# First full raw-Bass version of the layer: Fourier-feature linear attention, post-LayerNorm and top-2 mixture of experts, with hand-written semaphores on five engines

A Trainium2 kernel in raw Bass, reviewed for correctness before it was run.

## The reference

~~~python
import numpy as np
import jax
import jax.numpy as jnp
def _softmax(x, axis=-1):
    return jax.nn.softmax(x, axis=axis)
def _gelu(x):
    return jax.nn.gelu(x, approximate=True)
def _silu(x):
    return jax.nn.silu(x)
def _sigmoid(x):
    return jax.nn.sigmoid(x)
def _layernorm(x, axis=-1, eps=1e-05):
    m = jnp.mean(x, axis=axis, keepdims=True)
    v = jnp.var(x, axis=axis, keepdims=True)
    return (x - m) / jnp.sqrt(v + eps)
def _scatter_add(tgt, idx, src, axis=0):
    return tgt.at[idx].add(src)
def _segment_sum(src, seg, n):
    return jax.ops.segment_sum(src, seg, n)
kernel_name = 'mk_seq_postln_d1_jaxref_r8_811099'
def setup_inputs(seed: int=0):
    np.random.seed(seed)
    _w = jnp.asarray
    def _L0_attn_setup():
        import jax, jax.numpy as jnp
        import numpy as np
        import math
        D_MODEL = 128
        N_HEAD = 16
        D_HEAD = D_MODEL // N_HEAD
        D_KMAP = 128
        B, L = (4, 512)
        def _fourier_kernel(x, proj_mat):
            p = jnp.einsum('blhd,dm->blhm', x, proj_mat) / math.sqrt(D_HEAD)
            return jnp.concatenate([jnp.cos(p), jnp.sin(p)], axis=-1) / math.sqrt(D_KMAP)
        key = jax.random.key(seed)
        ks = jax.random.split(key, 10)
        s = 1.0 / math.sqrt(D_MODEL)
        inp = {'x': jax.random.normal(ks[0], (B, L, D_MODEL), dtype=jnp.float32), 'proj_mat': jax.random.normal(ks[1], (D_HEAD, D_KMAP), dtype=jnp.float32), 'Wq': jax.random.uniform(ks[2], (D_MODEL, D_MODEL), minval=-s, maxval=s), 'bq': jax.random.uniform(ks[3], (D_MODEL,), minval=-s, maxval=s), 'Wk': jax.random.uniform(ks[4], (D_MODEL, D_MODEL), minval=-s, maxval=s), 'bk': jax.random.uniform(ks[5], (D_MODEL,), minval=-s, maxval=s), 'Wv': jax.random.uniform(ks[6], (D_MODEL, D_MODEL), minval=-s, maxval=s), 'bv': jax.random.uniform(ks[7], (D_MODEL,), minval=-s, maxval=s), 'Wo': jax.random.uniform(ks[8], (D_MODEL, D_MODEL), minval=-s, maxval=s), 'bo': jax.random.uniform(ks[9], (D_MODEL,), minval=-s, maxval=s)}
        return inp
    _L0_attn_in = _L0_attn_setup()
    def _L0_ffn_setup():
        import jax, jax.numpy as jnp
        import numpy as np
        B, S, D = (4, 256, 128)
        EXP = 4
        H = EXP * D
        E = 8
        TOP_K = 2
        key = jax.random.key(seed)
        ks = jax.random.split(key, 8)
        scale1 = 1.0 / np.sqrt(D)
        scale2 = 1.0 / np.sqrt(H)
        x = jax.random.normal(ks[0], (B, S, D), dtype=jnp.float32)
        W1 = jax.random.uniform(ks[1], (E, D, H), jnp.float32, -scale1, scale1)
        b1 = jax.random.uniform(ks[2], (E, H), jnp.float32, -scale1, scale1)
        W2 = jax.random.uniform(ks[3], (E, H, D), jnp.float32, -scale2, scale2)
        b2 = jax.random.uniform(ks[4], (E, D), jnp.float32, -scale2, scale2)
        Wr = jax.random.uniform(ks[5], (D, E), jnp.float32, -scale1, scale1)
        br = jax.random.uniform(ks[6], (E,), jnp.float32, -scale1, scale1)
        return {'input_emb': x, 'W1': W1, 'b1': b1, 'W2': W2, 'b2': b2, 'Wr': Wr, 'br': br}
    _L0_ffn_in = _L0_ffn_setup()
    _d = {'L0_attn_x': _L0_attn_in['x'], 'L0_attn_proj_mat': _L0_attn_in['proj_mat'], 'L0_attn_Wq': _L0_attn_in['Wq'], 'L0_attn_bq': _L0_attn_in['bq'], 'L0_attn_Wk': _L0_attn_in['Wk'], 'L0_attn_bk': _L0_attn_in['bk'], 'L0_attn_Wv': _L0_attn_in['Wv'], 'L0_attn_bv': _L0_attn_in['bv'], 'L0_attn_Wo': _L0_attn_in['Wo'], 'L0_attn_bo': _L0_attn_in['bo'], 'L0_ffn_W1': _L0_ffn_in['W1'], 'L0_ffn_b1': _L0_ffn_in['b1'], 'L0_ffn_W2': _L0_ffn_in['W2'], 'L0_ffn_b2': _L0_ffn_in['b2'], 'L0_ffn_Wr': _L0_ffn_in['Wr'], 'L0_ffn_br': _L0_ffn_in['br']}
    _x0 = _d['L0_attn_x']
    _d['L0_attn_x'] = jax.random.normal(jax.random.fold_in(jax.random.key(seed), 1), (8, 512, 128), dtype=_x0.dtype)
    del _x0
    return _d
def reference(L0_attn_x, L0_attn_proj_mat, L0_attn_Wq, L0_attn_bq, L0_attn_Wk, L0_attn_bk, L0_attn_Wv, L0_attn_bv, L0_attn_Wo, L0_attn_bo, L0_ffn_W1, L0_ffn_b1, L0_ffn_W2, L0_ffn_b2, L0_ffn_Wr, L0_ffn_br):
    def _L0_attn_ref(x, proj_mat, Wq, bq, Wk, bk, Wv, bv, Wo, bo):
        import jax, jax.numpy as jnp
        import numpy as np
        import math
        D_MODEL = 128
        N_HEAD = 16
        D_HEAD = D_MODEL // N_HEAD
        D_KMAP = 128
        B, L = (4, 512)
        def _fourier_kernel(x, proj_mat):
            p = jnp.einsum('blhd,dm->blhm', x, proj_mat) / math.sqrt(D_HEAD)
            return jnp.concatenate([jnp.cos(p), jnp.sin(p)], axis=-1) / math.sqrt(D_KMAP)
        Bv, Lv, _ = x.shape
        q = (x @ Wq.T + bq).reshape(Bv, Lv, N_HEAD, D_HEAD)
        k = (x @ Wk.T + bk).reshape(Bv, Lv, N_HEAD, D_HEAD)
        v = (x @ Wv.T + bv).reshape(Bv, Lv, N_HEAD, D_HEAD)
        q_prime = _fourier_kernel(q, proj_mat)
        k_prime = _fourier_kernel(k, proj_mat)
        kv = jnp.einsum('blhm,blhd->bhmd', k_prime, v)
        out = jnp.einsum('blhm,bhmd->blhd', q_prime, kv)
        out = out.reshape(Bv, Lv, D_MODEL)
        return out @ Wo.T + bo
    def _L0_ffn_ref(input_emb, W1, b1, W2, b2, Wr, br):
        import jax, jax.numpy as jnp
        import numpy as np
        B, S, D = (4, 256, 128)
        EXP = 4
        H = EXP * D
        E = 8
        TOP_K = 2
        logits = jnp.einsum('bsd,de->bse', input_emb, Wr) + br
        route_w = jax.nn.softmax(logits, axis=-1)
        _, topk_idx = jax.lax.top_k(route_w, TOP_K)
        mask = jax.nn.one_hot(topk_idx, E, dtype=route_w.dtype).sum(-2)
        routed = route_w * mask
        routed = routed / routed.sum(axis=-1, keepdims=True)
        h = jax.nn.relu(jnp.einsum('bsd,edh->ebsh', input_emb, W1) + b1[:, None, None, :])
        expert_out = jnp.einsum('ebsh,ehd->ebsd', h, W2) + b2[:, None, None, :]
        return jnp.einsum('bse,ebsd->bsd', routed, expert_out)
    x = L0_attn_x
    x = _layernorm(x + _L0_attn_ref(x, L0_attn_proj_mat, L0_attn_Wq, L0_attn_bq, L0_attn_Wk, L0_attn_bk, L0_attn_Wv, L0_attn_bv, L0_attn_Wo, L0_attn_bo), axis=-1)
    x = _layernorm(x + _L0_ffn_ref(x, L0_ffn_W1, L0_ffn_b1, L0_ffn_W2, L0_ffn_b2, L0_ffn_Wr, L0_ffn_br), axis=-1)
    return x
_drawn_inputs = setup_inputs
def setup_inputs(seed=0):
    import zlib
    import numpy as np
    out = dict(_drawn_inputs(seed))
    spreads = {}
    factors = {'L0_attn_bq': 3.339,
     'L0_attn_bk': 2.935,
     'L0_attn_bo': 7.401,
     'L0_ffn_b1': 3.505,
     'L0_ffn_b2': 3.053}
    for name, (base, spread) in spreads.items():
        noise = np.random.default_rng([zlib.crc32(name.encode()), seed]).standard_normal(out[name].shape)
        drawn = base * np.exp(spread * noise) if base else spread * noise
        out[name] = jnp.asarray(drawn.astype(out[name].dtype))
    for name, factor in factors.items():
        out[name] = (out[name] * factor).astype(out[name].dtype)
    return out
~~~

## The kernel

A first version; none has passed the check yet.

The kernel runs the whole layer over eight batches in one program. It projects q and k, splits them into three bf16 parts, and bounces the parts through DRAM so that one 72-row bf16 matmul yields near-fp32 angles in turns. It subtracts the rounded turns in PSUM with an f16 negative identity and takes two Sin activations per unit, using cos = 1 − 2·sin² for the cosine half. The kv, output and Wo products share two PSUM banks and are interleaved with a 16-unit pipeline over three two-bank angle slots. The expert phase then reuses the feature ring for its W1 weights and activations, and hand-overs are ordered by counted semaphores.

~~~python
import math
from contextlib import ExitStack
import concourse.bass as bass
from concourse import mybir
F32 = mybir.dt.float32
BF16 = mybir.dt.bfloat16
F16 = mybir.dt.float16
ALU = mybir.AluOpType
ACT = mybir.ActivationFunctionType
AX = mybir.AxisListType
P = 128
BATCH, LEN = 8, 512
LT = LEN // P
TILES = BATCH * LT
HEADS, DH = 16, 8
HG = 4
G = HEADS // HG
PADH = P // G
FEAT = 128
SPL = 3
STK = SPL * SPL * DH
EXP, HID, HT = 8, 512, 4
UNITS = 16
UC = 1024
CHUNK = 2 * UC
RING = 4
N_LOADS = 9 + SPL * SPL + 2 * LT
N_WLOADS = BATCH + 6
N_SETUP = 9
RT_LOGITS = 14
SLOT = [0, 1, 2] * 5 + [1]
POOL_SQ = (1, 4, 6, 9, 12, 14)
TURN = 1.0 / (2.0 * math.pi * math.sqrt(DH))
MAGIC = 12582912.0
TWO_PI = 6.2831850051879883
EPS = 1e-5
KV_SCALE = 1.0 / FEAT
BIG = 1e37
def slot_prev(u):
    for d in range(1, UNITS + 1):
        if SLOT[(u - d) % UNITS] == SLOT[u]:
            return d
def before(u, pool):
    return sum((x in POOL_SQ) == pool for x in range(u))
def build(nc, x, proj, Wq, bq, Wk, bk, Wv, bv, Wo, bo, W1, b1, W2, b2, Wr, br,
          c_ident, c_negi, c_mask, c_rank, out):
    parts_dram = nc.dram_tensor("parts_dram", [BATCH, 2, SPL, P, LEN], BF16).ap()
    x_rows = x.rearrange("b (t p) d -> b p t d", p=P)
    out_rows = out.rearrange("b (t p) d -> b p t d", p=P)
    ctx = ExitStack()
    with ctx:
        def sb(name, shape, dt=F32):
            return ctx.enter_context(nc.sbuf_tensor(name, shape, dt))
        def sem(name):
            return ctx.enter_context(nc.semaphore(name))
        ident = sb("ident", [P, P])
        negi = sb("negi", [P, P], F16)
        mask = sb("mask", [STK, SPL])
        ones = sb("ones", [P, 2])
        w_raw = sb("w_raw", [P, 4, P])
        wo_pad = sb("wo_pad", [P, HG, G, PADH])
        wT = sb("wT", [P, 3, P])
        woT = sb("woT", [P, HG, P])
        bqk = sb("bqk", [P, 2])
        bqk_t = sb("bqk_t", [P, 2])
        bv_raw = sb("bv_raw", [P, LT, P])
        bv_bc = sb("bv_bc", [P, LT, P])
        bo_bc = sb("bo_bc", [P, LT, P])
        pr = sb("pr", [STK, 3, FEAT])
        prb = sb("prb", [STK, 3, FEAT], BF16)
        proj_stk = sb("proj_stk", [STK, FEAT], BF16)
        w2_s = sb("w2_s", [P, EXP, HT, P])
        wr_s = sb("wr_s", [P, EXP])
        br_bc = sb("br_bc", [P, EXP])
        rank = sb("rank", [P, EXP])
        b1_raw = sb("b1_raw", [EXP * HT, P])
        b1_s = sb("b1_s", [P, EXP * HT])
        b2_s = sb("b2_s", [EXP, P])
        eps_t = sb("eps_t", [P, LT])
        half_t = sb("half_t", [P, LT])
        x_all = sb("x_all", [P, TILES, P])
        x_in = sb("x_in", [P, LT, P])
        xT = sb("xT", [P, LEN])
        qk_f = sb("qk_f", [P, 2, LEN])
        parts = sb("parts", [P, 2, SPL, LEN], BF16)
        stk = sb("stk", [STK, 2, HG, G, LEN], BF16)
        v_pad = sb("v_pad", [P, LT * HEADS, PADH])
        turns = sb("turns", [P, 2, UC], F16)
        feats = sb("feats", [P, RING, 2, CHUNK])
        kvT = sb("kvT", [P, 2, FEAT])
        c_sum = sb("c_sum", [P, HG])
        v_sum = sb("v_sum", [P, 1])
        kv = sb("kv", [P, 2, P])
        outT = sb("outT", [P, HG, LEN])
        y = sb("y", [P, LT, P])
        stats = sb("stats", [P, LT, 6])
        mv = sb("mv", [P, LT, 2])
        rstd = sb("rstd", [P, LT])
        fflat = feats[:, :, :, :].rearrange("p a b c -> p (a b c)")
        w1_s = fflat[:, 0:4096].rearrange("p (e h) -> p e h", e=EXP)
        xnT = fflat[:, 4096:8192]
        hT = fflat[:, 8192:8192 + 2 * 4 * 512].rearrange("p (r j n) -> p r j n", r=2, j=HT)
        rt = fflat[:, 12288:12288 + 8 * 256].rearrange("p (k t e) -> p k t e", k=8, t=TILES)
        small = fflat[:, 14336:14336 + 8 * 32].rearrange("p (k t) -> p k t", k=8)
        gT = fflat[0:EXP, 14848:14848 + LEN]
        gates = rt[:, 4, :, :]
        g_now = sb("g_now", [P, LT, EXP])
        d_top, w_exp = small[:, 3:5, :], small[:, 5:7, :]
        ang = ctx.enter_context(nc.psum_tensor("ang", [P, 3, UC], F32))
        misc = ctx.enter_context(nc.psum_tensor("misc", [P, 2, 512], F32))
        h_bank = [ang[:, i // 2, (i % 2) * 512:(i % 2) * 512 + 512] for i in range(HT)]
        e_bank = [ang[:, 2, i * 512:(i + 1) * 512] for i in range(2)]
        s = {n: sem(n) for n in (
            "loads", "raw_T", "raw_ev", "pad_ok", "setup", "xin_in", "angles", "rounded", "reduced", "sines",
            "sq_v", "sq_p", "xT_mm", "xT_ev", "q_mm", "q_ev", "k_mm", "k_ev", "v_mm", "v_ev",
            "kvT_mm", "kvT_ev", "kv_mm", "kv_ev", "csum", "out_mm", "out_ev", "wo_mm", "y_ok", "bo_ok",
            "ln_stat", "ln_aggr", "ln_eps", "ln_pow", "xn_ok", "split", "parts_out", "moe_in", "xnT_mm", "xnT_ev",
            "lg_mm", "b1_ok", "rt", "rt_exp", "gates_ok", "h_mm", "h_act", "h_dve", "e_mm", "e_free", "e_sum",
            "gT_mm", "gT_ev", "gb_mm", "gb_ok", "done_out", "fin_ok", "wload", "vsum", "v_zero",
        )}
        stk_in = [[sem(f"stk_in{side}{g}") for g in range(HG)] for side in range(2)]
        block = ctx.enter_context(nc.Block())
        def wait(eng, name, per, b, off):
            sm = s[name] if isinstance(name, str) else name
            if isinstance(b, int):
                if per * b + off > 0:
                    eng.wait_ge(sm, per * b + off)
            else:
                eng.wait_ge(sm, b * per + off)
        def hold(eng, name, per, b, off, started):
            if not isinstance(b, int):
                eng.wait_ge(s[started], 1)
            wait(eng, name, per, b, off)
        def sequences(eng, body):
            body(0)
            with eng.Fori(1, BATCH - 1) as b:
                body(b)
            body(BATCH - 1)
        @block.sync
        def _(sp):
            n = 0
            sp.dma_start(x_in[:, :, :], x_rows[0]).then_inc(s["xin_in"], 16)
            for dst, src in (
                (ident[:, :], c_ident), (w_raw[:, 0, :], Wk), (w_raw[:, 1, :], Wq), (w_raw[:, 2, :], Wv),
                (w_raw[:, 3, :], Wo), (bqk[:, 0:1], bk.rearrange("(p o) -> p o", o=1)),
                (bqk[:, 1:2], bq.rearrange("(p o) -> p o", o=1)),
                (negi[:, :], c_negi), (mask[:, :], c_mask),
            ):
                sp.dma_start(dst, src).then_inc(s["loads"], 16)
                n += 1
            for r in range(SPL * SPL):
                sp.dma_start(pr[r * DH:(r + 1) * DH, 0, :], proj).then_inc(s["loads"], 16)
                n += 1
            for t in range(LT):
                sp.dma_start(bv_raw[:, t, :], bv.partition_broadcast(P)).then_inc(s["loads"], 16)
                sp.dma_start(bo_bc[:, t, :], bo.partition_broadcast(P)).then_inc(s["loads"], 16)
                n += 2
            assert n == N_LOADS
            def stack(b):
                def write(side):
                    hold(sp, "split", 8, b, 4 * side + 4, "xin_in")
                    dst = parts_dram[b, side].rearrange("i r n -> r i n")
                    sp.dma_start(dst, parts[:, side, :, :]).then_inc(s["parts_out"], 16)
                    hold(sp, "parts_out", 32, b, 16 * side + 16, "xin_in")
                def read(side, hg):
                    hold(sp, "angles", UNITS, b, 4 * hg + 2 * side + 2 - UNITS, "xin_in")
                    for i in range(SPL):
                        src = parts_dram[b, side, i, hg * 32:hg * 32 + 32, :].rearrange("(g d) n -> d g n", g=G)
                        for j in range(SPL):
                            r = (i * SPL + j) * DH
                            sp.dma_start(stk[r:r + DH, side, hg, :, :], src).then_inc(stk_in[side][hg], 16)
                write(0)
                read(0, 0)
                write(1)
                read(1, 0)
                for hg in range(1, HG):
                    read(0, hg)
                    read(1, hg)
            def load_x(b):
                hold(sp, "xT_mm", 1, b, 0, "xin_in")
                sp.dma_start(x_in[:, :, :], x_rows[b]).then_inc(s["xin_in"], 16)
            stack(0)
            load_x(1)
            for t in range(BATCH):
                sp.dma_start(x_all[:, t * LT:(t + 1) * LT, :], x_rows[t]).then_inc(s["wload"], 16)
            sp.dma_start(w2_s[:, :, :, :], W2.rearrange("e (j p) d -> p e j d", p=P)).then_inc(s["wload"], 16)
            sp.dma_start(wr_s[:, :], Wr).then_inc(s["wload"], 16)
            sp.dma_start(br_bc[:, :], br.partition_broadcast(P)).then_inc(s["wload"], 16)
            sp.dma_start(rank[:, :], c_rank.partition_broadcast(P)).then_inc(s["wload"], 16)
            sp.dma_start(b1_raw[:, :], b1.rearrange("e (j p) -> (e j) p", p=P)).then_inc(s["wload"], 16)
            sp.dma_start(b2_s[:, :], b2).then_inc(s["wload"], 16)
            stack(1)
            load_x(2)
            with sp.Fori(2, BATCH - 1) as b:
                stack(b)
                load_x(b + 1)
            stack(BATCH - 1)
            wait(sp, "out_mm", HG, BATCH - 1, HG)
            wait(sp, "kvT_mm", HG, BATCH - 1, HG)
            sp.dma_start(w1_s, W1.rearrange("e d h -> d e h")).then_inc(s["moe_in"], 16)
            with sp.Fori(0, BATCH) as b:
                hold(sp, "fin_ok", 1, b, 1, "xin_in")
                sp.dma_start(out_rows[b], x_all[:, bass.ds(b * LT, LT), :]).then_inc(s["done_out"], 16)
            sp.wait_ge(s["done_out"], 16 * BATCH)
        @block.tensor
        def _(pe):
            pe.wait_ge(s["loads"], 16 * N_LOADS)
            for i in range(3):
                mm = pe.transpose(misc[:, 0, i * P:(i + 1) * P], w_raw[:, i, :], ident[:, :])
            mm.then_inc(s["raw_T"], 1)
            pe.wait_ge(s["pad_ok"], 2)
            for i in range(HG):
                mm = pe.transpose(misc[:, 1, i * P:(i + 1) * P],
                                  wo_pad[:, i, :, :].rearrange("p g w -> p (g w)"), ident[:, :])
            mm.then_inc(s["raw_T"], 1)
            def x_T(b):
                wait(pe, "xin_in", 16, b, 16)
                if isinstance(b, int) and b == 0:
                    pe.wait_ge(s["raw_ev"], 2)
                else:
                    wait(pe, "v_ev", 1, b, 0)
                for t in range(LT):
                    mm = pe.transpose(misc[:, 0, t * P:(t + 1) * P], x_in[:, t, :], ident[:, :])
                mm.then_inc(s["xT_mm"], 1)
            def project(side, bank, free, b):
                name = "kq"[side]
                wait(pe, "xT_ev", 1, b, 1)
                if free:
                    wait(pe, *free)
                pe.matmul(misc[:, bank, :], wT[:, side, :], xT[:, :], start=True, stop=True)\
                    .then_inc(s[name + "_mm"], 1)
            x_T(0)
            project(0, 1, None, 0)
            project(1, 0, None, 0)
            def angles(b, u):
                c, half = u // 2, u % 2
                hg, side = c // 2, c % 2
                if half == 0:
                    wait(pe, stk_in[side][hg], 16 * SPL * SPL, b, 16 * SPL * SPL)
                wait(pe, "sines", UNITS, b, u - slot_prev(u) + 1)
                a = ang[:, SLOT[u], :]
                if side == 0:
                    for t in range(2):
                        for g in range(G):
                            at = (t * G + g) * FEAT
                            tok = (2 * half + t) * P
                            mm = pe.matmul(a[:, at:at + FEAT], stk[:, 0, hg, g, tok:tok + P], proj_stk[:, :],
                                           start=(g == 0), stop=False, skip_group_check=True)
                else:
                    for t in range(2):
                        mm = pe.matmul(a[:, t * 512:(t + 1) * 512], proj_stk[:, :],
                                       stk[:, 1, hg, 2 * half + t, :], start=True, stop=False,
                                       skip_group_check=True)
                mm.then_inc(s["angles"], 1)
            def reduce_turns(b, u):
                wait(pe, "rounded", UNITS, b, u + 1)
                for t in range(2):
                    mm = pe.matmul(ang[:, SLOT[u % UNITS], t * 512:(t + 1) * 512], negi[:, :],
                                   turns[:, u % 2, t * 512:(t + 1) * 512], start=False, stop=True,
                                   skip_group_check=True)
                mm.then_inc(s["reduced"], 1)
            def squared(b, u):
                wait(pe, "sq_v", UNITS - len(POOL_SQ), b, before(u + 1, False))
                wait(pe, "sq_p", len(POOL_SQ), b, before(u + 1, True))
            def kv_product(b, hg, free):
                c = 2 * hg
                squared(b, 2 * c + 1)
                wait(pe, "v_ev", 1, b, 1)
                wait(pe, *free)
                f = feats[:, c % RING, :, :]
                for t in range(LT):
                    for g in range(G):
                        at = (t * G + g) * FEAT
                        o = misc[32 * g:32 * g + 32, 0, :]
                        w = v_pad[:, t * HEADS + hg * G + g, :]
                        pe.matmul(o[:, 0:2 * FEAT].rearrange("p (a m) -> p a m", a=2), w, f[:, :, at:at + FEAT],
                                  start=(t == 0), stop=False, skip_group_check=True)
                    for g in range(G):
                        o = misc[32 * g:32 * g + 32, 0, :]
                        w = v_pad[:, t * HEADS + hg * G + g, :]
                        mm = pe.matmul(o[:, 2 * FEAT:2 * FEAT + 2], w, ones[:, :],
                                       start=False, stop=(t == LT - 1), skip_group_check=True)
                mm.then_inc(s["kvT_mm"], 1)
            def kv_turn(b, hg, free):
                wait(pe, "kvT_ev", HG, b, hg + 1)
                wait(pe, *free)
                for a in range(2):
                    mm = pe.transpose(misc[:, 1, a * P:(a + 1) * P], kvT[:, a, :], ident[:, :])
                mm.then_inc(s["kv_mm"], 1)
            def out_product(b, hg, free):
                c = 2 * hg + 1
                squared(b, 2 * c + 1)
                wait(pe, "kv_ev", HG, b, hg + 1)
                wait(pe, *free)
                for a in range(2):
                    for g in range(G):
                        mm = pe.matmul(misc[32 * g:32 * g + 32, 0, :], kv[:, a, 32 * g:32 * g + 32],
                                       feats[:, c % RING, a, g * LEN:(g + 1) * LEN],
                                       start=(a == 0), stop=(a == 1), skip_group_check=True)
                mm.then_inc(s["out_mm"], 1)
            def v_product(b):
                wait(pe, "kvT_ev", HG, b, 0)
                if isinstance(b, int) and b == 0:
                    pe.wait_ge(s["q_ev"], 1)
                    pe.wait_ge(s["xT_ev"], 1)
                for t in range(LT):
                    mm = pe.matmul(misc[:, 0, t * P:(t + 1) * P], xT[:, t * P:(t + 1) * P], wT[:, 2, :],
                                   start=True, stop=True)
                mm.then_inc(s["v_mm"], 1)
            def wo_product(b):
                wait(pe, "out_ev", HG, b, HG)
                for t in range(LT):
                    for hg in range(HG):
                        mm = pe.matmul(misc[:, 1, t * P:(t + 1) * P], outT[:, hg, t * P:(t + 1) * P],
                                       woT[:, hg, :], start=(hg == 0), stop=(hg == HG - 1))
                mm.then_inc(s["wo_mm"], 1)
            def body(b):
                first = isinstance(b, int) and b == 0
                last = isinstance(b, int) and b == BATCH - 1
                for u in range(UNITS):
                    angles(b, u)
                    if not (first and u == 0):
                        reduce_turns(b, u - 1)
                    if u == 0 and not first:
                        kv_product(b - 1, HG - 1, ("out_ev", HG, b, -1))
                    if u == 1:
                        if not first:
                            kv_turn(b - 1, HG - 1, ("kv_ev", HG, b, -1))
                        v_product(b)
                    if u == 2 and not first:
                        out_product(b - 1, HG - 1, ("v_ev", 1, b, 1))
                    if u == 3 and not last:
                        if not first:
                            wait(pe, "out_ev", HG, b, 0)
                        x_T(b + 1)
                    if u == 4:
                        kv_product(b, 0, ("xT_ev", 1, b, 2) if not last else ("out_ev", HG, b, 0))
                    if u == 5:
                        kv_turn(b, 0, ("k_ev", 1, b, 1) if first else ("kv_ev", HG, b, 0))
                        if not last:
                            project(0, 1, ("kv_ev", HG, b, 1), b + 1)
                    if u == 6:
                        if not first:
                            if last:
                                wait(pe, "kv_ev", HG, b, 1)
                            else:
                                wait(pe, "k_ev", 1, b, 2)
                            wo_product(b - 1)
                        out_product(b, 0, ("kvT_ev", HG, b, 1))
                    if u == 7 and not last:
                        project(1, 0, ("out_ev", HG, b, 1), b + 1)
                    if u == 8:
                        kv_product(b, 1, ("q_ev", 1, b, 2) if not last else ("out_ev", HG, b, 1))
                    if u == 9:
                        kv_turn(b, 1, ("k_ev", 1, b, 2) if first else ("y_ok", 1, b, 0))
                    if u == 10:
                        out_product(b, 1, ("kvT_ev", HG, b, 2))
                    if u == 12:
                        kv_product(b, 2, ("out_ev", HG, b, 2))
                    if u == 13:
                        kv_turn(b, 2, ("kv_ev", HG, b, 2))
                    if u == 14:
                        out_product(b, 2, ("kvT_ev", HG, b, 3))
            sequences(pe, body)
            e = BATCH
            reduce_turns(e, -1)
            kv_product(e - 1, HG - 1, ("out_ev", HG, e, -1))
            kv_turn(e - 1, HG - 1, ("kv_ev", HG, e, -1))
            out_product(e - 1, HG - 1, ("kvT_ev", HG, e, 0))
            pe.wait_ge(s["kv_ev"], HG * e)
            wo_product(e - 1)
            pe.wait_ge(s["wload"], 16 * N_WLOADS)
            pe.wait_ge(s["xn_ok"], BATCH)
            pe.wait_ge(s["sines"], UNITS * BATCH)
            for b in range(BATCH):
                if b >= 2:
                    pe.wait_ge(s["xnT_ev"], b - 1)
                for t in range(LT):
                    mm = pe.transpose(misc[:, b % 2, t * P:(t + 1) * P], x_all[:, b * LT + t, :], ident[:, :])
                mm.then_inc(s["xnT_mm"], 1)
            pe.wait_ge(s["xnT_ev"], BATCH)
            for t in range(TILES):
                mm = pe.matmul(misc[:, 0, t * EXP:(t + 1) * EXP], xnT[:, t * P:(t + 1) * P], wr_s[:, :],
                               start=True, stop=True)
            mm.then_inc(s["lg_mm"], 1)
            pe.transpose(misc[:, 1, 0:EXP * HT], b1_raw[:, :], ident[0:EXP * HT, 0:EXP * HT])\
                .then_inc(s["lg_mm"], 1)
            pe.wait_ge(s["moe_in"], 16)
            for b in range(BATCH):
                pe.wait_ge(s["gates_ok"], 1)
                if b >= 1:
                    pe.wait_ge(s["gT_ev"], b)
                for t in range(LT):
                    mm = pe.transpose(misc[0:EXP, 0, t * P:(t + 1) * P], gates[:, b * LT + t, :], ident[:, :])
                mm.then_inc(s["gT_mm"], 1)
                pe.wait_ge(s["gT_ev"], b + 1)
                if b >= 1:
                    pe.wait_ge(s["gb_ok"], b)
                else:
                    pe.wait_ge(s["b1_ok"], 1)
                for t in range(LT):
                    mm = pe.matmul(misc[:, 1, t * P:(t + 1) * P], gT[:, t * P:(t + 1) * P], b2_s[:, :],
                                   start=True, stop=True)
                mm.then_inc(s["gb_mm"], 1)
            def first_layer(b, e):
                for j in range(HT):
                    if e >= 1:
                        if j < 2:
                            wait(pe, "h_act", 2 * EXP, b, 2 * (e - 1) + j + 1)
                        else:
                            wait(pe, "h_dve", 2 * EXP, b, 2 * (e - 1) + j - 1)
                    pe.matmul(h_bank[j], w1_s[:, e, j * P:(j + 1) * P], xnT[:, bass.ds(b * LEN, LEN)],
                              start=True, stop=True).then_inc(s["h_mm"], 1)
            def second_layer(b, e):
                wait(pe, "h_act", 2 * EXP, b, 2 * e + 2)
                wait(pe, "h_dve", 2 * EXP, b, 2 * e + 2)
                wait(pe, "e_free", EXP, b, e + 1)
                for t in range(LT):
                    for j in range(HT):
                        mm = pe.matmul(e_bank[e % 2][:, t * P:(t + 1) * P], hT[:, e % 2, j, t * P:(t + 1) * P],
                                       w2_s[:, e, j, :], start=(j == 0), stop=(j == HT - 1))
                mm.then_inc(s["e_mm"], 1)
            with pe.Fori(0, BATCH) as b:
                for e in range(EXP):
                    first_layer(b, e)
                    if e >= 1:
                        second_layer(b, e - 1)
                second_layer(b, EXP - 1)
        @block.scalar
        def _(act):
            def out_evac(b, hg):
                wait(act, "out_mm", HG, b, hg + 1)
                wait(act, "csum", HG, b, hg + 1)
                act.activation(outT[:, hg, :], misc[:, 0, :], ACT.Identity, bias=c_sum[:, hg:hg + 1])\
                    .then_inc(s["out_ev"], 1)
            def proj_evac(b, side):
                wait(act, "kq"[side] + "_mm", 1, b, 1)
                wait(act, "split", 8, b, 4 * side - 4)
                act.activation(qk_f[:, side, :], misc[:, 1 - side, :], ACT.Identity,
                               bias=bqk_t[:, side:side + 1], scale=TURN).then_inc(s["kq"[side] + "_ev"], 1)
            def sines(b, u):
                c, half = u // 2, u % 2
                wait(act, "reduced", UNITS, b, u + 1)
                if half == 0:
                    wait(act, ("kvT_mm", "out_mm")[c % 2], HG, b, c // 2 - 1)
                a = ang[:, SLOT[u], :]
                f = feats[:, c % RING, :, half * UC:(half + 1) * UC]
                act.activation(f[:, 0, :], a, ACT.Sin, scale=TWO_PI)
                act.activation(f[:, 1, :], a, ACT.Sin, scale=TWO_PI / 2).then_inc(s["sines"], 1)
            act.wait_ge(s["setup"], 1)
            proj_evac(0, 0)
            proj_evac(0, 1)
            def body(b):
                first = isinstance(b, int) and b == 0
                last = isinstance(b, int) and b == BATCH - 1
                for u in range(UNITS):
                    if u == 2 and not first:
                        out_evac(b - 1, HG - 1)
                    if u in (6, 10, 14):
                        out_evac(b, (u - 6) // 4)
                    if u == 5 and not last:
                        proj_evac(b + 1, 0)
                    if u == 7 and not last:
                        proj_evac(b + 1, 1)
                    sines(b, u)
            sequences(act, body)
            out_evac(BATCH - 1, HG - 1)
            act.wait_ge(s["rt"], RT_LOGITS)
            act.activation(w_exp, d_top, ACT.Exp).then_inc(s["rt_exp"], 1)
            act.wait_ge(s["b1_ok"], 1)
            with act.Fori(0, BATCH) as b:
                for e in range(EXP):
                    for j in range(2):
                        wait(act, "h_mm", EXP * HT, b, e * HT + j + 1)
                        act.activation(hT[:, e % 2, j, :], h_bank[j], ACT.Relu,
                                       bias=b1_s[:, e * HT + j:e * HT + j + 1]).then_inc(s["h_act"], 1)
        @block.vector
        def _(dve):
            dve.memset(wo_pad[:, :, :, :], 0.0).then_inc(s["pad_ok"], 1)
            dve.memset(ones[:, :], 1.0)
            dve.memset(eps_t[:, :], EPS)
            dve.memset(half_t[:, :], -0.5)
            dve.wait_ge(s["loads"], 16 * N_LOADS)
            dve.wait_ge(s["pad_ok"], 1)
            dve.tensor_copy(wo_pad[:, :, :, 0:DH],
                            w_raw[:, 3, :].rearrange("p (a g d) -> p a g d", a=HG, g=G)).then_inc(s["pad_ok"], 1)
            dve.tensor_scalar(bqk_t[:, :], bqk[:, :], TURN, None, ALU.mult).then_inc(s["setup"], 1)
            dve.tensor_scalar(bv_bc[:, :, :], bv_raw[:, :, :], KV_SCALE, None, ALU.mult)
            dve.wait_ge(s["raw_T"], 1)
            dve.tensor_copy(wT[:, :, :].rearrange("p a n -> p (a n)"), misc[:, 0, 0:3 * P]).then_inc(s["raw_ev"], 1)
            dve.wait_ge(s["raw_T"], 2)
            dve.tensor_copy(woT[:, :, :].rearrange("p a n -> p (a n)"), misc[:, 1, :]).then_inc(s["raw_ev"], 1)
            n_set = [1]
            def chain(ins):
                n_set[0] += 1
                ins.then_inc(s["setup"], 1)
                dve.wait_ge(s["setup"], n_set[0])
            def x_evac(b):
                wait(dve, "xT_mm", 1, b, 1)
                dve.tensor_copy(xT[:, :], misc[:, 0, :]).then_inc(s["xT_ev"], 1)
            x_evac(0)
            for i in range(SPL):
                chain(dve.tensor_copy(prb[:, i, :], pr[:, i, :]))
                if i < SPL - 1:
                    chain(dve.tensor_tensor(pr[:, i + 1, :], pr[:, i, :], prb[:, i, :], ALU.subtract))
            chain(dve.tensor_scalar(pr[:, 0, :], prb[:, 0, :], mask[:, 0:1], None, ALU.mult))
            chain(dve.scalar_tensor_tensor(out=pr[:, 1, :], in0=prb[:, 1, :], scalar=mask[:, 1:2],
                                           in1=pr[:, 0, :], op0=ALU.mult, op1=ALU.add))
            chain(dve.scalar_tensor_tensor(out=proj_stk[:, :], in0=prb[:, 2, :], scalar=mask[:, 2:3],
                                           in1=pr[:, 1, :], op0=ALU.mult, op1=ALU.add))
            assert n_set[0] == N_SETUP
            def round_turns(b, u):
                wait(dve, "angles", UNITS, b, u + 1)
                wait(dve, "reduced", UNITS, b, u - 1)
                dve.tensor_scalar(turns[:, u % 2, :], ang[:, SLOT[u], :], MAGIC, -MAGIC, ALU.add, ALU.add)\
                    .then_inc(s["rounded"], 1)
            def square(b, u):
                if u % UNITS in POOL_SQ:
                    return
                wait(dve, "sines", UNITS, b, u + 1)
                f = feats[:, (u % UNITS) // 2 % RING, 1, (u % 2) * UC:(u % 2 + 1) * UC]
                dve.tensor_tensor(f, f, f, ALU.mult).then_inc(s["sq_v"], 1)
            def kvT_evac(b, hg):
                wait(dve, "kvT_mm", HG, b, hg + 1)
                m = misc[:, 0, :]
                dve.tensor_copy(v_sum[:, :], m[:, 2 * FEAT:2 * FEAT + 1]).then_inc(s["vsum"], 1)
                dve.tensor_copy(kvT[:, 0, :], m[:, 0:FEAT])
                wait(dve, "vsum", HG, b, hg + 1)
                dve.tensor_scalar(kvT[:, 1, :], m[:, FEAT:2 * FEAT], -2.0, v_sum[:, 0:1], ALU.mult, ALU.add)\
                    .then_inc(s["kvT_ev"], 1)
                wait(dve, "kvT_ev", HG, b, hg + 1)
                wait(dve, "out_ev", HG, b, hg + 1 - HG)
                dve.tensor_reduce(c_sum[:, hg:hg + 1], kvT[:, 1, :], AX.X, ALU.add).then_inc(s["csum"], 1)
            def kv_evac(b, hg):
                wait(dve, "kv_mm", HG, b, hg + 1)
                dve.tensor_copy(kv[:, 0, :], misc[:, 1, 0:P])
                dve.tensor_scalar(kv[:, 1, :], misc[:, 1, P:2 * P], -2.0, None, ALU.mult).then_inc(s["kv_ev"], 1)
            def v_evac(b):
                wait(dve, "v_mm", 1, b, 1)
                dve.scalar_tensor_tensor(out=v_pad[:, :, 0:DH],
                                         in0=misc[:, 0, :].rearrange("p (a d) -> p a d", d=DH), scalar=KV_SCALE,
                                         in1=bv_bc[:, :, :].rearrange("p t (h d) -> p (t h) d", d=DH),
                                         op0=ALU.mult, op1=ALU.add).then_inc(s["v_ev"], 1)
            def moments(n, base):
                for t in range(LT):
                    ins = dve.bn_stats(stats[:, t, :], y[:, t, :])
                ins.then_inc(s["ln_stat"], 1)
                hold(dve, "ln_stat", 1, n, base + 1, "bo_ok")
                for t in range(LT):
                    ins = dve.bn_aggr(mv[:, t, :], stats[:, t, :])
                ins.then_inc(s["ln_aggr"], 1)
            def normalize(n, base, b, done):
                wait(dve, "ln_pow", 1, n, base + 1)
                for t in range(LT):
                    ins = dve.tensor_scalar(x_tile(b, t), y[:, t, :], mv[:, t, 0:1], rstd[:, t:t + 1],
                                            ALU.subtract, ALU.mult)
                ins.then_inc(s[done], 1)
            def x_tile(b, t):
                if isinstance(b, int):
                    return x_all[:, b * LT + t, :]
                return x_all[:, bass.ds(b * LT + t, 1), :].rearrange("p a d -> p (a d)")
            def residual(b):
                wait(dve, "wo_mm", 1, b, 1)
                dve.wait_ge(s["bo_ok"], BATCH)
                dve.wait_ge(s["wload"], 16 * N_WLOADS)
                xb = x_all[:, b * LT:(b + 1) * LT, :] if isinstance(b, int) else x_all[:, bass.ds(b * LT, LT), :]
                dve.tensor_tensor(y[:, :, :], misc[:, 1, :].rearrange("p (t d) -> p t d", t=LT), xb, ALU.add)\
                    .then_inc(s["y_ok"], 1)
                wait(dve, "y_ok", 1, b, 1)
                moments(b, 0)
            def body(b):
                first = isinstance(b, int) and b == 0
                last = isinstance(b, int) and b == BATCH - 1
                for u in range(UNITS):
                    round_turns(b, u)
                    if not (first and u < 2):
                        square(b, u - 2)
                    if u == 0 and not first:
                        kvT_evac(b - 1, HG - 1)
                    if u == 1:
                        if not first:
                            kv_evac(b - 1, HG - 1)
                        v_evac(b)
                    if u == 3 and not last:
                        x_evac(b + 1)
                    if u in (4, 8, 12):
                        kvT_evac(b, u // 4 - 1)
                    if u in (5, 9, 13):
                        kv_evac(b, u // 4 - 1)
                    if u == 6 and not first:
                        residual(b - 1)
                    if u == 7 and not first:
                        normalize(b - 1, 0, b - 1, "xn_ok")
            sequences(dve, body)
            e = BATCH
            square(e, -2)
            square(e, -1)
            kvT_evac(e - 1, HG - 1)
            kv_evac(e - 1, HG - 1)
            residual(e - 1)
            normalize(e - 1, 0, e - 1, "xn_ok")
            for b in range(BATCH):
                dve.wait_ge(s["xnT_mm"], b + 1)
                dve.tensor_copy(xnT[:, b * LEN:(b + 1) * LEN], misc[:, b % 2, :]).then_inc(s["xnT_ev"], 1)
            n_rt = [0]
            def rchain(ins):
                n_rt[0] += 1
                ins.then_inc(s["rt"], 1)
                dve.wait_ge(s["rt"], n_rt[0])
            def per_tile(v):
                return v.unsqueeze(2).broadcast_to([P, TILES, EXP])
            def over_tiles(v):
                return v.unsqueeze(1).broadcast_to([P, TILES, EXP])
            L, eq, hot1, hot2 = (rt[:, k, :, :] for k in range(4))
            dve.wait_ge(s["lg_mm"], 2)
            rchain(dve.tensor_tensor(L, misc[:, 0, 0:TILES * EXP].rearrange("p (t e) -> p t e", e=EXP),
                                     over_tiles(br_bc[:, :]), ALU.add))
            dve.tensor_copy(b1_s[:, :], misc[:, 1, 0:EXP * HT]).then_inc(s["b1_ok"], 1)
            def top(hot, m, r):
                rchain(dve.tensor_reduce(m, L, AX.X, ALU.max))
                rchain(dve.tensor_tensor(eq, L, per_tile(m), ALU.is_equal))
                rchain(dve.tensor_tensor(eq, eq, over_tiles(rank[:, :]), ALU.mult))
                rchain(dve.tensor_reduce(r, eq, AX.X, ALU.max))
                rchain(dve.tensor_tensor(hot, over_tiles(rank[:, :]), per_tile(r), ALU.is_equal))
            m1, m2, r_top = small[:, 0, :], small[:, 1, :], small[:, 2, :]
            top(hot1, m1, r_top)
            rchain(dve.scalar_tensor_tensor(out=L, in0=hot1, scalar=-BIG, in1=L, op0=ALU.mult, op1=ALU.add))
            top(hot2, m2, r_top)
            rchain(dve.tensor_tensor(small[:, 3, :], m1, m1, ALU.subtract))
            rchain(dve.tensor_tensor(small[:, 4, :], m2, m1, ALU.subtract))
            assert n_rt[0] == RT_LOGITS
            dve.wait_ge(s["rt_exp"], 1)
            g1, g2, tot = small[:, 5, :], small[:, 6, :], small[:, 7, :]
            rchain(dve.tensor_tensor(tot, g1, g2, ALU.add))
            rchain(dve.reciprocal(tot, tot))
            rchain(dve.tensor_tensor(g1, g1, tot, ALU.mult))
            rchain(dve.tensor_tensor(g2, g2, tot, ALU.mult))
            rchain(dve.tensor_tensor(hot1, hot1, per_tile(g1), ALU.mult))
            rchain(dve.tensor_tensor(hot2, hot2, per_tile(g2), ALU.mult))
            dve.tensor_tensor(gates, hot1, hot2, ALU.add).then_inc(s["gates_ok"], 1)
            for b in range(BATCH):
                dve.wait_ge(s["gT_mm"], b + 1)
                if b >= 1:
                    dve.wait_ge(s["gb_mm"], b)
                dve.tensor_copy(gT, misc[0:EXP, 0, :]).then_inc(s["gT_ev"], 1)
                dve.wait_ge(s["gb_mm"], b + 1)
                xb = x_all[:, b * LT:(b + 1) * LT, :]
                dve.tensor_tensor(xb, misc[:, 1, :].rearrange("p (t d) -> p t d", t=LT), xb, ALU.add)\
                    .then_inc(s["gb_ok"], 1)
            dve.wait_ge(s["gates_ok"], 1)
            dve.wait_ge(s["gb_ok"], BATCH)
            dve.memset(v_sum[:, :], 0.0).then_inc(s["e_free"], 1)
            dve.memset(g_now[:, :, :], 0.0).then_inc(s["e_free"], 1)
            dve.wait_ge(s["e_free"], 2)
            def hidden(b, e):
                for j in range(2, HT):
                    wait(dve, "h_mm", EXP * HT, b, e * HT + j + 1)
                    dve.tensor_scalar(hT[:, e % 2, j, :], h_bank[j], b1_s[:, e * HT + j:e * HT + j + 1], 0.0,
                                      ALU.add, ALU.max).then_inc(s["h_dve"], 1)
            def add_expert(b, e):
                wait(dve, "e_mm", EXP, b, e + 1)
                wait(dve, "e_sum", EXP + 1, b, e + 1)
                for t in range(LT):
                    src = (x_tile(b, t) if e == 0 else y[:, t, :])
                    ins = dve.scalar_tensor_tensor(out=y[:, t, :], in0=e_bank[e % 2][:, t * P:(t + 1) * P],
                                                   scalar=g_now[:, t, e:e + 1], in1=src, op0=ALU.mult, op1=ALU.add)
                ins.then_inc(s["e_sum"], 1)
                wait(dve, "e_sum", EXP + 1, b, e + 2)
                dve.memset(v_sum[:, :], 0.0).then_inc(s["e_free"], 1)
            with dve.Fori(0, BATCH) as b:
                dve.tensor_copy(g_now[:, :, :], gates[:, bass.ds(b * LT, LT), :]).then_inc(s["e_sum"], 1)
                for e in range(EXP):
                    hidden(b, e)
                    if e >= 1:
                        add_expert(b, e - 1)
                add_expert(b, EXP - 1)
                moments(b, BATCH)
                normalize(b, BATCH, b, "fin_ok")
        @block.gpsimd
        def _(pool):
            pool.memset(v_pad[:, :, :], 0.0).then_inc(s["v_zero"], 1)
            def split(b, side):
                wait(pool, "kq"[side] + "_ev", 1, b, 1)
                hold(pool, "parts_out", 32, b, 16 * side - 16, "v_zero")
                f = qk_f[:, side, :]
                p = parts[:, side, :, :]
                n = 4 * side
                pool.tensor_copy(p[:, 0, :], f).then_inc(s["split"], 1)
                wait(pool, "split", 8, b, n + 1)
                pool.tensor_tensor(f, f, p[:, 0, :], ALU.subtract).then_inc(s["split"], 1)
                hold(pool, "split", 8, b, n + 2, "v_zero")
                pool.tensor_copy(p[:, 1, :], f).then_inc(s["split"], 1)
                wait(pool, "split", 8, b, n + 3)
                pool.tensor_tensor(p[:, 2, :], f, p[:, 1, :], ALU.subtract).then_inc(s["split"], 1)
            def square(b, u):
                if u % UNITS not in POOL_SQ:
                    return
                wait(pool, "sines", UNITS, b, u + 1)
                f = feats[:, (u % UNITS) // 2 % RING, 1, (u % 2) * UC:(u % 2 + 1) * UC]
                pool.tensor_tensor(f, f, f, ALU.mult).then_inc(s["sq_p"], 1)
            def rsqrt(n, base):
                wait(pool, "ln_aggr", 1, n, base + 1)
                pool.tensor_tensor(rstd[:, :], mv[:, :, 1], eps_t[:, :], ALU.add).then_inc(s["ln_eps"], 1)
                wait(pool, "ln_eps", 1, n, base + 1)
                pool.tensor_tensor(rstd[:, :], rstd[:, :], half_t[:, :], ALU.pow).then_inc(s["ln_pow"], 1)
            split(0, 0)
            split(0, 1)
            pool.wait_ge(s["wload"], 16 * N_WLOADS)
            def body(b):
                first = isinstance(b, int) and b == 0
                last = isinstance(b, int) and b == BATCH - 1
                for u in range(UNITS):
                    if not (first and u < 2):
                        square(b, u - 2)
                    if first and u % 2 == 1:
                        t = u // 2 * LT
                        xb = x_all[:, t:t + LT, :]
                        pool.tensor_tensor(xb, xb, bo_bc[:, :, :], ALU.add).then_inc(s["bo_ok"], 1)
                    if u == 6 and not last:
                        split(b + 1, 0)
                    if u == 7 and not first:
                        rsqrt(b - 1, 0)
                    if u == 8 and not last:
                        split(b + 1, 1)
            sequences(pool, body)
            square(BATCH, -2)
            square(BATCH, -1)
            rsqrt(BATCH - 1, 0)
            with pool.Fori(0, BATCH) as b:
                rsqrt(b, BATCH)
_INS = ["attn_x", "attn_proj_mat", "attn_Wq", "attn_bq", "attn_Wk", "attn_bk", "attn_Wv", "attn_bv", "attn_Wo",
        "attn_bo", "ffn_W1", "ffn_b1", "ffn_W2", "ffn_b2", "ffn_Wr", "ffn_br"]
def constants():
    import numpy as np
    mask = np.zeros((STK, SPL), np.float32)
    for r in range(STK):
        mask[r, r // DH % SPL] = 1.0
    return [np.eye(P, dtype=np.float32), -np.eye(P, dtype=np.float16), mask,
            np.arange(EXP, 0, -1).astype(np.float32)]
def kernel(**inputs):
    import numpy as _np
    import concourse.bacc as _bacc
    from concourse import mybir as _mybir
    from concourse.bass_utils import run_bass_kernel_spmd as _run
    nc = _bacc.Bacc("TRN2", target_bir_lowering=False, num_devices=1)
    arrays, args = {}, []
    every = [(n, _np.ascontiguousarray(inputs["L0_" + n])) for n in _INS]
    every += [(f"const{i}", c) for i, c in enumerate(constants())]
    for name, a in every:
        arrays[name] = a
        args.append(nc.dram_tensor(name, a.shape, _mybir.dt.from_np(a.dtype), kind="ExternalInput").ap())
    args.append(nc.dram_tensor("out", (BATCH, LEN, P), F32, kind="ExternalOutput").ap())
    build(nc, *args)
    r = _run(nc, [arrays], core_ids=[0])
    return r.results[0]["out"]
~~~

## The check

The check is the build for the chip, then a run in the instruction-level simulator with its race detector on. The run must end, and the outputs must be finite and agree with the reference within bounds. The ways it can end:

A. it passes
B. a data race: two accesses to the same memory (SBUF, PSUM or DRAM) that nothing orders, a PSUM bank conflict among them
C. a semaphore race: a wait that different increments can meet, or an increment or clear that is not ordered with a wait and can change what the wait sees
D. deadlock or hang: instructions wait on each other for ever, whether the build finds the cycle, the simulator stops, or the run times out
E. NaN or inf turns up in an output or on the way
F. wrong values: finite, but they differ from the reference by more than the check allows
G. a read of memory that was never written or still holds another tile's data, or an access out of bounds
H. the build refuses the kernel: no space, an operand or instruction that the hardware rules do not allow, or a check of the builder such as low-precision accumulation
I. the chip stops the program with an error

## The review, before the run

**Space.** SBUF comes to about 184 KiB per partition. PSUM is `ang` with six banks plus `misc` with two, which is exactly eight. The aliases in `fflat` end at 15360 of 16384 elements.

**Angle slots.** `slot_prev` gives 4, 2, 4 for units 0, 1, 2, then 3, and 2 for unit 15. The wait `sines ≥ 16b + u − d + 1` matches the previous user of each slot. With d = 2 the needed reduction was issued one step earlier, so there is no cycle. `turns[u % 2]` is guarded by `reduced ≥ 16b + u − 1`.

**Feature ring.** `sines` waits for `4b + c//2 − 1` products, which is chunk c−4. The square counts are 10 on Vector and 6 on Pool per batch, and `before` agrees. The w1 load waits for 32 on both product semaphores.

**`misc` banks.** Bank 0 runs kv(3), v, out(3), x_T, kv(0), out(0), q, kv(1), out(1), kv(2), out(2). Each `free` wait names the evacuation of the entry before it. Bank 1 (kv turns, k, Wo) also closes, including the first and last batch branches.

**Written bits.** In the angle groups `start=(g == 0)` clears a bank and later heads overwrite clear columns. The `ones` columns start clear in their own quadrant. This agrees with the Trainium skill's PSUM page on per-bank, per-quadrant clearing.

**DMA counts.** `loads` is 26×16, `wload` is 14×16 and each `stk_in` is 9×16 per batch. Every wait on these three is for the full total. Writes to `parts_dram` are waited for before the reads.

**Expert phase.** `e_sum` rises 9 per batch. `e_free` has two seeds plus 8 per batch, and `e + 1` is the right threshold. `RT_LOGITS` counts to 14. `hT` reuse is covered because `first_layer(e)` follows `second_layer(e-2)` on PE.

**Same-engine hazards.** `vsum`, `kvT_ev`, `y_ok`, `ln_stat`, `ln_eps`, `split` and the two chains cover read-after-write on one engine. `ones`, `eps_t` and the `v_pad` memset are covered by later increments of their writers.

**Numerics.** Reduced turns lie in ±0.5 and `TWO_PI` is slightly below 2π, so Sin stays in range. Layouts, scales and the tie-breaking rank agree with the reference.

**Least trusted place: `proj_stk`.** Vector writes it with the last `chain(...)`, which takes `setup` to 9 (`N_SETUP`). PE reads it in `angles` as `proj_stk[:, :]`, on either operand side.

PE never waits on `setup`. Its waits before `angles(0, 0)` are `loads`, `pad_ok ≥ 2`, `raw_ev ≥ 2`, `xin_in`, `xT_ev ≥ 1` and `stk_in[0][0]`.

- `raw_ev`, `pad_ok` and `xT_ev` are all raised by Vector before the chain begins, since `x_evac(0)` precedes the `for i in range(SPL)` loop.
- `stk_in[0][0]` goes back through SP (`split`), Pool (`k_ev`) and Scalar. On `setup`, Scalar waits only for `act.wait_ge(s["setup"], 1)`, which the `bqk_t` scaling satisfies alone.
- Vector's next signal after the chain is `rounded`, which itself waits for `angles`.

No path therefore leads from increments 2 to 9 of `setup` to the first angle matmul. `N_SETUP` appears only in an assert, whereas `N_LOADS` and `RT_LOGITS` are waited for on another engine.

In simulated time the eight short Vector operations should finish well before the evacuation, the Pool split and two DMA trips. The values would then probably be right and nothing unwritten would be read. A detector that follows ordering rather than luck still reports a Vector write against a PE read of `proj_stk`.

**Smaller doubts.** `ALU.pow` in a Pool `tensor_tensor`, PE outputs starting at partition 96, and register-valued waits inside `Fori` could upset the build. Nothing in the code shows that they do.

Chances: A 8, B 76, C 3, D 3, E 1, F 2, G 2, H 4, I 1.

Forecast: B

## The result

The version failed with a data race.

~~~text
RaceCondition: Single-core race (core 0)
READ(proj_stk) without proper synchronization with prior op WRITE(proj_stk) which is DVE instruction #18, but this READ is only synchronized with DVE instructions through #10.
Prior Instruction I-2752 : DVE TensorScalarPtr wait:S[setup]>=8 out=[dt.bfloat16@proj_stk_set:[[128, 72], [1, 128]]] in=[dt.bfloat16@prb_set+256:[[384, 72], [1, 128]], dt.float32@mask_set+2:[[3, 72], [1, 1]], dt.float32@pr_set+128:[[384, 72], [1, 128]]] op0=AluOpType.mult reverse0=False op1=AluOpType.add reverse1=False apply_transpose=False is_tensor_scalar_addr=False is_scalar_tensor_tensor=True is_tensor_tensor_scan=False negate_second_output=False  update:S[setup]++1
Current Instruction I-635 :  PE Matmult wait:S[stk_in00]>=144 out=[dt.float32@ang_set:[[3072, 128], [1, 128]]] in=[dt.bfloat16@proj_stk_set:[[128, 72], [1, 128]], dt.bfloat16@stk_set:[[16384, 72], [1, 128]]] start_tensor_calc=True stop_tensor_calc=False tile_size=(128, 128) tile_position=(0, 0) 
~~~

## The repair

A later version passed the same check. Against the failing version:

~~~diff
--- before.py
+++ after.py
@@ -116,7 +116,7 @@
             "kvT_mm", "kvT_ev", "kv_mm", "kv_ev", "csum", "out_mm", "out_ev", "wo_mm", "y_ok", "bo_ok",
             "ln_stat", "ln_aggr", "ln_eps", "ln_pow", "xn_ok", "split", "parts_out", "moe_in", "xnT_mm", "xnT_ev",
             "lg_mm", "b1_ok", "rt", "rt_exp", "gates_ok", "h_mm", "h_act", "h_dve", "e_mm", "e_free", "e_sum",
-            "gT_mm", "gT_ev", "gb_mm", "gb_ok", "done_out", "fin_ok", "wload", "vsum", "v_zero",
+            "gT_mm", "gT_ev", "gb_mm", "gb_ok", "done_out", "fin_ok", "wload", "vsum", "v_zero", "held",
         )}
         stk_in = [[sem(f"stk_in{side}{g}") for g in range(HG)] for side in range(2)]
         block = ctx.enter_context(nc.Block())
@@ -127,10 +127,10 @@
                     eng.wait_ge(sm, per * b + off)
             else:
                 eng.wait_ge(sm, b * per + off)
-        def hold(eng, name, per, b, off, started):
+        def hold(eng, name, per, b, off):
+            wait(eng, name, per, b, off)
             if not isinstance(b, int):
-                eng.wait_ge(s[started], 1)
-            wait(eng, name, per, b, off)
+                eng.sem_inc(s["held"], 1)
         def sequences(eng, body):
             body(0)
             with eng.Fori(1, BATCH - 1) as b:
@@ -158,12 +158,12 @@
             assert n == N_LOADS
             def stack(b):
                 def write(side):
-                    hold(sp, "split", 8, b, 4 * side + 4, "xin_in")
+                    hold(sp, "split", 8, b, 4 * side + 4)
                     dst = parts_dram[b, side].rearrange("i r n -> r i n")
                     sp.dma_start(dst, parts[:, side, :, :]).then_inc(s["parts_out"], 16)
-                    hold(sp, "parts_out", 32, b, 16 * side + 16, "xin_in")
+                    hold(sp, "parts_out", 32, b, 16 * side + 16)
                 def read(side, hg):
-                    hold(sp, "angles", UNITS, b, 4 * hg + 2 * side + 2 - UNITS, "xin_in")
+                    hold(sp, "angles", UNITS, b, 4 * hg + 2 * side + 2 - UNITS)
                     for i in range(SPL):
                         src = parts_dram[b, side, i, hg * 32:hg * 32 + 32, :].rearrange("(g d) n -> d g n", g=G)
                         for j in range(SPL):
@@ -177,7 +177,7 @@
                     read(0, hg)
                     read(1, hg)
             def load_x(b):
-                hold(sp, "xT_mm", 1, b, 0, "xin_in")
+                hold(sp, "xT_mm", 1, b, 0)
                 sp.dma_start(x_in[:, :, :], x_rows[b]).then_inc(s["xin_in"], 16)
             stack(0)
             load_x(1)
@@ -199,7 +199,7 @@
             wait(sp, "kvT_mm", HG, BATCH - 1, HG)
             sp.dma_start(w1_s, W1.rearrange("e d h -> d e h")).then_inc(s["moe_in"], 16)
             with sp.Fori(0, BATCH) as b:
-                hold(sp, "fin_ok", 1, b, 1, "xin_in")
+                hold(sp, "fin_ok", 1, b, 1)
                 sp.dma_start(out_rows[b], x_all[:, bass.ds(b * LT, LT), :]).then_inc(s["done_out"], 16)
             sp.wait_ge(s["done_out"], 16 * BATCH)
         @block.tensor
@@ -361,6 +361,7 @@
                         kv_turn(b, 2, ("kv_ev", HG, b, 2))
                     if u == 14:
                         out_product(b, 2, ("kvT_ev", HG, b, 3))
+            pe.wait_ge(s["setup"], N_SETUP)
             sequences(pe, body)
             e = BATCH
             reduce_turns(e, -1)
@@ -545,7 +546,7 @@
                 for t in range(LT):
                     ins = dve.bn_stats(stats[:, t, :], y[:, t, :])
                 ins.then_inc(s["ln_stat"], 1)
-                hold(dve, "ln_stat", 1, n, base + 1, "bo_ok")
+                hold(dve, "ln_stat", 1, n, base + 1)
                 for t in range(LT):
                     ins = dve.bn_aggr(mv[:, t, :], stats[:, t, :])
                 ins.then_inc(s["ln_aggr"], 1)
@@ -681,14 +682,14 @@
             pool.memset(v_pad[:, :, :], 0.0).then_inc(s["v_zero"], 1)
             def split(b, side):
                 wait(pool, "kq"[side] + "_ev", 1, b, 1)
-                hold(pool, "parts_out", 32, b, 16 * side - 16, "v_zero")
+                hold(pool, "parts_out", 32, b, 16 * side - 16)
                 f = qk_f[:, side, :]
                 p = parts[:, side, :, :]
                 n = 4 * side
                 pool.tensor_copy(p[:, 0, :], f).then_inc(s["split"], 1)
                 wait(pool, "split", 8, b, n + 1)
                 pool.tensor_tensor(f, f, p[:, 0, :], ALU.subtract).then_inc(s["split"], 1)
-                hold(pool, "split", 8, b, n + 2, "v_zero")
+                hold(pool, "split", 8, b, n + 2)
                 pool.tensor_copy(p[:, 1, :], f).then_inc(s["split"], 1)
                 wait(pool, "split", 8, b, n + 3)
                 pool.tensor_tensor(p[:, 2, :], f, p[:, 1, :], ALU.subtract).then_inc(s["split"], 1)
~~~

## Which parts matter

Each of these was run through the same check:

- only the part of the repair at lines 119 to 119 (from `"gT_mm", "gT_ev", "gb_mm", "gb_ok", "done_out", "fin_ok", "wload", "vs`) of the failing version: failed with a data race, as before

## Why

**The fault.** `proj_stk` is written by the last `chain(dve.scalar_tensor_tensor(out=proj_stk[:, :], ...` on the Vector engine and read by the angle matmuls on PE. Nothing that PE waits for before its first angle matmul, directly or through another engine, covers that write.

**Counting Vector's instructions.** In code order, counting from 1 and leaving out waits:

- 1–4: the four memsets of `wo_pad`, `ones`, `eps_t` and `half_t`.
- 5: the `wo_pad` copy. 6: the `bqk_t` scaling, which is the first `setup` increment. 7: the `bv_bc` scaling.
- 8 and 9: the `wT` and `woT` copies, which raise `raw_ev`.
- 10: `x_evac(0)`, which raises `xT_ev`.
- 11–15: the `for i in range(SPL)` loop, three copies and two subtractions.
- 16–18: the masked combination. Number 18 writes `proj_stk`.

The message names exactly these two ends: the write is "DVE instruction #18" and the read is synchronized "through #10". The write carries `wait:S[setup]>=8` and `update:S[setup]++1`, so it takes `setup` to 9, which is `N_SETUP`.

**Why PE knows only #10.** The reading matmul waits for `S[stk_in00]>=144`, which is 16 × 9 for batch 0. It is the matmul of `angles(0, 0)` with t = 0 and g = 0, because both `ang_set` and `stk_set` have no offset and `start` is true.

- PE's earlier waits on Vector are `pad_ok`, `raw_ev` and `xT_ev`. The latest of these is #10.
- The `stk_in` path runs back through SP's loads, Pool's `split`, and Scalar's `k_ev`. Scalar waits for `act.wait_ge(s["setup"], 1)`, which is only #6, and for `k_mm`, which PE issues after `xT_ev`, again #10.
- Instructions 11 to 18 raise nothing but `setup`, and no other engine waits for `setup` above 1. Vector's next signal is `rounded`, which comes after `angles`.

Apart from its definition, `N_SETUP` stood only in `assert n_set[0] == N_SETUP`. That checks the count of increments while the program is built and orders nothing at run time.

**The repair.** The line that addresses the reported pair is `pe.wait_ge(s["setup"], N_SETUP)` before `sequences(pe, body)`. Only Vector increments `setup`, and each chained instruction waits for the one before it. The value 9 therefore means the `proj_stk` write has completed. The wait stands before every angle matmul in PE's program, so it covers every later batch too. This is a cure, not a silencing: it adds the missing ordering edge. It adds no cycle, since the chain needs nothing from PE beyond `x_T(0)`, which PE issues earlier.

**The rest of the diff.** The new semaphore name `"held"`, run alone, failed with a data race as before. The new `hold` drops the preliminary wait on a `started` semaphore and adds `eng.sem_inc(s["held"], 1)` after the real wait, but only when `b` is not an integer. In the prelude and batch 0, where this race lies, `hold` reduces to the same plain `wait` in both versions. PE does not call `hold` at all. Those changes cannot order this write and read.

**Not settled.** The PE wait without the `hold` rewrite was not run, nor was the `hold` rewrite without the wait. The evidence shows the whole repair passing. It does not show whether the old `hold` would have failed later, because the failing run reported this race only. The smallest repair supported by the reasoning is the single PE wait (not run).

## On a chip

The missing ordering exists on a chip too: the Trainium skill's architecture overview ("The Big Picture") says that engines run in parallel, synchronize only through semaphores, and that unsynchronized access to the same memory is a real hazard. If PE ran ahead, batch 0's first angles would be computed from an unfinished `proj_stk`. The code puts an evacuation, a Pool split and two DMA trips before the read, so the write would probably land first; no chip run shows either outcome.

## The review in hindsight

The review was right in both cause and letter. The deciding step was to take one cross-engine buffer, list every wait PE makes before its first read, and place each wait's increment against the writer in Vector's code order: "`raw_ev`, `pad_ok` and `xT_ev` are all raised by Vector before the chain begins". It then followed the indirect route through `stk_in`, SP, Pool and Scalar and saw that Scalar's `setup` wait stops at 1. The tool's "#10" against "#18" is the same finding in numbers.

The remark that `N_SETUP` appears only in an assert, while `N_LOADS` and `RT_LOGITS` are waited for on another engine, was a quick textual confirmation. The review also kept likely timing apart from ordering, and so did not talk itself into a pass.

It did not discuss `hold`, which the later version rewrote, but no run shows a fault there.

## What to carry to other kernels

In hand-synchronized code, check constants prepared in a prologue as carefully as loop buffers: for each one, find the semaphore value raised by its last write, or by a later increment of its writer that covers it, and the wait for that value, directly or through another engine, on every engine that reads it. A wait for the first increment of a counted semaphore covers no write that comes after that increment. A count that appears in a build-time assert but in no wait orders nothing. A long path before the read does not help unless some link of that path depends on the write.
